# A change to a kernel

A Trainium2 kernel in raw Bass. Each change is traced through the code before it is run; then its result is given, and at the end why.

## The kernel

This version passes the check below. Parts that the changes do not touch are left out, as marked.

~~~python
import concourse.bass as bass
from concourse import mybir
from contextlib import ExitStack
F32 = mybir.dt.float32
BF16 = mybir.dt.bfloat16
U32 = mybir.dt.uint32
ALU = mybir.AluOpType
ACT = mybir.ActivationFunctionType
AX = mybir.AxisListType
P = 128
BATCH, SEQ, C = 4, 1024, 128
T = BATCH * SEQ
NT = T // P
GROUP = 512
# ... lines 15 to 20 left out
    def __init__(self, eng, sem, base=0):
        self.eng, self.sem, self.base, self.n = eng, sem, base, 0
    def link(self, ins):
        self.n += 1
        ins.then_inc(self.sem, 1)
        self.eng.wait_ge(self.sem, self.base + self.n)
def bcast(ap, n):
    return ap.unsqueeze(len(ap.shape)).to_broadcast(list(ap.shape) + [n])
class Stage:
# ... lines 30 to 37 left out
    def sb(self, name, shape, dt=F32):
        return self.ctx.enter_context(self.nc.sbuf_tensor(f"{self.name}_{name}", shape, dt))
    def ps(self, name, shape=(P, 512), dt=F32):
        return self.ctx.enter_context(self.nc.psum_tensor(f"{self.name}_{name}", list(shape), dt))
    def sem(self, name):
        self.sems.append(self.nc.alloc_semaphore(f"{self.name}_{name}"))
        return self.sems[-1]
class Norm:
    def __init__(self, nc, s, X, XN, XT, ident, banks):
        self.nc, self.X, self.XN, self.XT, self.ident, self.banks = nc, X, XN, XT, ident, banks
# ... lines 48 to 50 left out
        self.stats_done, self.var_ready, self.std_ready, self.rstd_ready, self.xn_ready, self.t_ready, self.xt_ready, self.chain = (s.sem(f"ln_{n}") for n in (
            "stats_done", "var_ready", "std_ready", "rstd_ready", "xn_ready", "t_ready", "xt_ready", "chain"))
# ... lines 53 to 100 left out
def mixer_and_top2(nc, X, XN, XT, ident, x_dram, in_proj_w, A_log, B_mat, C_mat, out_proj_w, ln_w, ln_b, gate_w, gate_b, w1, b1, w2, b2):
    DI, DS = B_mat.shape
# ... lines 103 to 106 left out
    E, H = w1.shape[0], w1.shape[2]
    HT = H // P
    NH = E * HT
# ... lines 110 to 114 left out
    LAST_TURN, NORM_IN, PROJECT, MIXED, GATES, STD, TURN_IN, LOGITS, EXP, REACH, SPREAD_W = 1, 2, 4, 9, 10, 13, 15, 18, 21, 20, 27
# ... lines 116 to 130 left out
    with Stage(nc, "mix") as s:
# ... lines 132 to 142 left out
        xs, gate, y = (s.sb(n, [P, CT, SEQ]) for n in ("xs", "gate", "y"))
        S, G = (s.sb(n, [P, NSEG, SEQ]) for n in ("S", "G"))
# ... lines 145 to 151 left out
        gw = s.sb("gw", [P, E])
# ... lines 153 to 164 left out
        lg, ex, rank, tmp = (s.sb(n, [P, TPB, E]) for n in ("lg", "ex", "rank", "tmp"))
# ... lines 166 to 171 left out
        pj, po, ph = ([s.ps(f"{n}{k}") for k in range(2)] for n in ("pj", "po", "ph"))
        acc, tr = s.ps("acc"), s.ps("tr")
        w_in, c_in, w_mm, w_copied, exp_ready, pj_mm, pj_used, scanned, y_ready = (s.sem(n) for n in (
# ... lines 175 to 179 left out
        logits_mm, shifted, ex_ready, w_ready, wt_mm, wt_copied, up_mm, relu_done, h_ready, down_mm = (s.sem(n) for n in (
# ... lines 181 to 187 left out
        with nc.Block() as block:
# ... lines 189 to 220 left out
            def _(pe):
# ... lines 222 to 231 left out
                def gates(b, k):
# ... lines 233 to 251 left out
                def logits(b):
# ... lines 253 to 307 left out
                def experts(b):
# ... lines 309 to 318 left out
                for k in range(CT):
                    last = nc.tensor.transpose(pj[1][:, k * P:(k + 1) * P], wo[:, k * P:(k + 1) * P], ident[:])
# ... lines 321 to 343 left out
            def _(act):
# ... lines 345 to 417 left out
                def experts(b):
# ... lines 419 to 488 left out
            def _(dve):
                c = Chain(dve, ch)
                tt, ts, stt, redu = nc.vector.tensor_tensor, nc.vector.tensor_scalar, nc.vector.scalar_tensor_tensor, nc.vector.tensor_reduce
                def correct(b, k, d):
# ... lines 493 to 496 left out
                    L = limS[:].rearrange("p k d -> p (k d)")[:, bass.ds(n, 1)]
# ... lines 498 to 505 left out
                def scan(b, k):
                    if k % CT == 0:
                        dve.wait_ge(pj_used, 8 * b + 4)
                    dr, ct = divmod(k, CT)
                    src = xs[:, ct] if dr == 0 else xs[:, ct, ::-1]
                    c.link(nc.vector.tensor_tensor_scan(S[:, k], decay[:].to_broadcast([P, SEQ]), src, 0.0, ALU.mult, ALU.add))
                def reaches(b):
                    dve.sem_inc(scanned, 1)
                    c.link(redu(mx[:], S[:], AX.X, ALU.max, apply_absolute_value=True))
                    for dr in range(2):
                        last = tt(reach[:, dr * CT:(dr + 1) * CT], absB[:], mx[:, dr * CT:(dr + 1) * CT].to_broadcast([P, CT, DS]), ALU.mult)
# ... lines 517 to 590 left out
                def route(b):
                    dve.wait_ge(logits_mm, b + 1)
                    c.link(tt(lg[:], po[0][:, 0:TPB * E].rearrange("p (t e) -> p t e", e=E), gb[:].unsqueeze(1).to_broadcast([P, TPB, E]), ALU.add))
                    c.link(redu(red[:], lg[:], AX.X, ALU.max))
                    tt(lg[:], lg[:], red[:].to_broadcast([P, TPB, E]), ALU.subtract).then_inc(shifted, 1)
# ... lines 596 to 600 left out
                    stt(lg[:], rank[:], 1.5, ex[:], ALU.is_lt, ALU.mult).then_inc(w_ready, 1)
# ... lines 602 to 621 left out
                for d in range(DS):
                    last = nc.vector.memset(bit[:, :, d:d + 1], float(1 << d))
# ... lines 624 to 654 left out
def relu_attention(nc, X, XN, XT, ident, Wq, Wk, Wv):
# ... lines 656 to 662 left out
    with Stage(nc, "attn") as s:
# ... lines 664 to 677 left out
        w_in, w_mm, w_copied, mask_made, wqk_ready, xb_ready, q_mm, v_mm, q_dve, q_act, v_dve, v_act = (s.sem(n) for n in (
# ... lines 679 to 686 left out
        with nc.Block() as block:
            @block.sync
            def _(sp):
                for dst, src in ((wq, Wq), (wk, Wk), (wv, Wv)):
                    sp.dma_start(dst[:], src.rearrange("h e d -> e h d")).then_inc(w_in, 16)
# ... lines 692 to 709 left out
            def _(pe):
                pe.wait_ge(w_in, 48)
                for h in range(H):
                    nc.tensor.matmul(sc[h // 4][:, (h % 4) * C:(h % 4 + 1) * C], wq[:, h], wk[:, h], start=True, stop=True)
                    last = nc.tensor.transpose(sc[2 + h // 4][:, (h % 4) * C:(h % 4 + 1) * C], wv[:, h], ident[:])
                last.then_inc(w_mm, 1)
# ... lines 716 to 820 left out
def moe_grouped(nc, X, XN, XT, ident, router_w, bias, up_w, down_w, shared_up, shared_down):
    E, I = router_w.shape[0], up_w.shape[2]
# ... lines 823 to 836 left out
    with Stage(nc, "grp") as s:
# ... lines 838 to 855 left out
        ph, lx, po, tr = ([s.ps(f"{n}{k}") for k in range(2)] for n in ("ph", "lx", "po", "tr"))
        lgb = [ph[0], ph[1], po[0], po[1], tr[1], lx[0], lx[1], tr[0]]
        rw_in, bias_in, w_in, made, rwT_mm, rwT_ready, logits_mm, sg_ready, c_ready, ct_mm, ct_ready = (s.sem(n) for n in (
# ... lines 859 to 864 left out
        with nc.Block() as block:
            @block.sync
            def _(sp):
# ... lines 868 to 871 left out
                sp.dma_start(bs[:], bias.rearrange("(a e) -> a e", a=1).to_broadcast([P, E])).then_inc(bias_in, 16)
                sp.dma_start(up[:], up_w.rearrange("e c i -> c e i")).then_inc(w_in, 16)
                sp.dma_start(down[:], down_w.rearrange("(j a) i c -> (a i) j c", a=EPT)).then_inc(w_in, 16)
                sp.dma_start(sup[:], shared_up).then_inc(w_in, 16)
                sp.dma_start(sdown[:], shared_down.rearrange("(k p) c -> p k c", p=P)).then_inc(w_in, 16)
# ... lines 877 to 894 left out
            def _(pe):
# ... lines 896 to 908 left out
                def down_product(J):
# ... lines 910 to 914 left out
                    nc.tensor.matmul(po[g % 2][:], w, h[:, J % HB], start=(j == 0), stop=(j == NJ - 1)).then_inc(down_mm, 1)
# ... lines 916 to 925 left out
                def logits(g):
# ... lines 927 to 930 left out
                    ins.then_inc(logits_mm, 1)
# ... lines 932 to 937 left out
                pe.wait_ge(w_in, 64)
# ... lines 939 to 953 left out
            def _(act):
# ... lines 955 to 969 left out
                def take_out(g):
# ... lines 971 to 973 left out
                    nc.scalar.activation(oT[:, g % 2], po[g % 2][:], ACT.Copy).then_inc(o_copied, 1)
# ... lines 975 to 978 left out
                for g in range(NG):
                    if g + 1 < NG:
                        norm.take(act, g + 1)
                    act.wait_ge(logits_mm, g + 1)
# ... lines 983 to 1093 left out
def selective_scan(nc, X, XN, XT, ident, in_proj_w, conv_w, conv_b, x_proj_w, A_log, D, out_proj_w):
# ... lines 1095 to 1098 left out
    L = 64
# ... lines 1100 to 1102 left out
    CPG = GROUP // L
    ROW = 1 + 2 * N
    with Stage(nc, "ssm") as s:
# ... lines 1106 to 1118 left out
        after = s.sb("after", [P, P])
        ones = s.sb("ones", [P, P])
# ... lines 1121 to 1124 left out
        own = s.sb("own", [P, CPG, L])
# ... lines 1126 to 1148 left out
        E = s.sb("E", [P, 2, GROUP])
# ... lines 1150 to 1158 left out
        w_in, c_in, w_mm, w_copied, wx_ready, made, padded, negA_ready = (s.sem(n) for n in (
# ... lines 1160 to 1173 left out
        with nc.Block() as block:
            @block.sync
            def _(sp):
                sp.dma_start(wi[:], in_proj_w.rearrange("(k p) c -> p k c", p=P)).then_inc(w_in, 16)
                sp.dma_start(wx[:], x_proj_w).then_inc(w_in, 16)
                sp.dma_start(wo[:], out_proj_w).then_inc(w_in, 16)
# ... lines 1180 to 1182 left out
                sp.dma_start(negA[:], A_log.rearrange("(a n) -> a n", a=1).to_broadcast([P, N])).then_inc(c_in, 16)
# ... lines 1184 to 1186 left out
            def _(pool):
# ... lines 1188 to 1190 left out
                nc.gpsimd.memset(ones[:], 1.0).then_inc(made, 1)
                nc.gpsimd.memset(halves[:], 1.0).then_inc(made, 1)
                nc.gpsimd.memset(steps[:], 1.0).then_inc(made, 1)
                nc.gpsimd.memset(own[:], 1.0).then_inc(made, 1)
# ... lines 1195 to 1219 left out
                def front(b):
# ... lines 1221 to 1223 left out
                    nc.gpsimd.tensor_tensor(VV[:], le[:].unsqueeze(1).to_broadcast([P, TPB, P]), bcast(delta[:, b % 2], P), ALU.mult).then_inc(VV_ready, 1)
                    for g in range(2):
                        pool.wait_ge(ed_done, 2 * b + g + 1)
                        nc.gpsimd.tensor_tensor(ed[:, g], ed[:, g], own[:].rearrange("p c t -> p (c t)"), ALU.mult).then_inc(own_done, 1)
# ... lines 1228 to 1242 left out
            def _(pe):
                pe.wait_ge(w_in, 48)
                for k in range(2 * CT):
                    nc.tensor.transpose(pj[0][:, k * P:(k + 1) * P], wi[:, k], ident[:])
                for k in range(CT):
                    nc.tensor.transpose(pj[1][:, k * P:(k + 1) * P], wo[:, k * P:(k + 1) * P], ident[:])
                    last = nc.tensor.transpose(sm[:, k * P:k * P + ROW], wx[:, k * P:(k + 1) * P], ident[0:ROW, 0:ROW])
                last.then_inc(w_mm, 1)
# ... lines 1251 to 1265 left out
                def front(b):
# ... lines 1267 to 1304 left out
                    nc.tensor.matmul(tp[0][:], ones[:], VV[:, 0:4].rearrange("p i t -> p (i t)"), start=True, stop=True).then_inc(inc_mm, 1)
                    pe.wait_ge(wa_done, b + 1)
                    pe.wait_ge(B_ready, b + 1)
                    nc.tensor.matmul(sm[:], ones[:], VV[:, 4:8].rearrange("p i t -> p (i t)"), start=True, stop=True).then_inc(inc_mm, 1)
# ... lines 1309 to 1468 left out
            def _(dve):
# ... lines 1470 to 1477 left out
                nc.vector.tensor_copy(wxC[:, :, 0:3 * N].rearrange("p k (a n) -> p k a n", a=3),
                                      wxT[:, :, 1 + N:].unsqueeze(2).to_broadcast([P, CT, 3, N])).then_inc(wx_ready, 2)
# ... lines 1480 to 1497 left out
                def front(b):
# ... lines 1499 to 1512 left out
                    tt(wa[:], negA[:].unsqueeze(1).to_broadcast([P, TPB, N]), bcast(sm[:, TPB * ROW:TPB * ROW + TPB], N), ALU.mult).then_inc(wa_done, 1)
                    if b:
                        dve.wait_ge(Pd_ready, b)
                    for g in range(2):
# ... lines 1517 to 1519 left out
                        tt(pa[:, :, c0 + 1:c0 + 1 + m], bcast(negA[:], m), total.unsqueeze(1).to_broadcast([P, N, m]), ALU.mult).then_inc(pa_done, 1)
# ... lines 1521 to 1523 left out
                    tt(W2[:], wa[:].unsqueeze(2).to_broadcast([P, TPB, HALF, N]), bcast(halves[:], N), ALU.mult).then_inc(W2_ready, 1)
# ... lines 1525 to 1546 left out
                def mask(b):
# ... lines 1548 to 1550 left out
                    tt(Mt[:].rearrange("p i (h t) -> p i h t", h=HALF), acc[:].rearrange("p (i t) -> p i t", t=L).unsqueeze(2).to_broadcast([P, TPB, HALF, L]),
                       le[:].rearrange("p (h t) -> p h t", h=HALF).unsqueeze(1).to_broadcast([P, TPB, HALF, L]), ALU.mult).then_inc(Mt_ready, 1)
# ... lines 1553 to 1578 left out
def capacity_route(nc, X, XN, XT, ident, router_w, idx, rows, capacity, prefetch):
    E = router_w.shape[0]
    with Stage(nc, "route") as s:
        rw = s.sb("rw", [E, C])
        rwT = s.sb("rwT", [P, E])
        lg, ex, rank, tmp, hot = (s.sb(n, [P, NT, E]) for n in ("lg", "ex", "rank", "tmp", "hot"))
# ... lines 1585 to 1587 left out
        before = s.sb("before", [P, P])
# ... lines 1589 to 1602 left out
        number = s.sb("number", [P, NT], mybir.dt.int32)
        own, first = s.sb("own", [P, NT, 1]), s.sb("first", [P, E])
        bank = [s.ps(f"bank{k}") for k in range(8)]
        rw_in, made, rwT_mm, rwT_ready, logits_mm, shifted, exp_ready, prob_ready, pb_mm, pb_ready = (s.sem(n) for n in (
# ... lines 1607 to 1611 left out
        with nc.Block() as block:
# ... lines 1613 to 1617 left out
            def _(pool):
                nc.gpsimd.memset(steep[:], 100.0).then_inc(steep_made, 1)
                nc.gpsimd.memset(before[:], LEAST).then_inc(made, 1)
                nc.gpsimd.iota(number[:], pattern=[[P, NT]], base=(E - 1) * capacity, channel_multiplier=1).then_inc(made, 1)
# ... lines 1622 to 1627 left out
            def _(pe):
# ... lines 1629 to 1631 left out
                def logits(g):
# ... lines 1633 to 1640 left out
                logits(NG - 1).then_inc(logits_mm, 1)
                pe.wait_ge(prob_ready, 1)
                for i in range(NT):
# ... lines 1644 to 1646 left out
                    nc.tensor.transpose(bank[2 + g % 2][:, k * P:(k + 1) * P], prob[:, i].to_broadcast([P, P]), ident[:]).then_inc(pb_mm, 1)
# ... lines 1648 to 1663 left out
            def _(act):
# ... lines 1665 to 1673 left out
                nc.scalar.activation(ex[:], lg[:], ACT.Exp).then_inc(exp_ready, 1)
# ... lines 1675 to 1696 left out
            def _(dve):
                c = Chain(dve, ch)
                tt, ts, stt, redu = nc.vector.tensor_tensor, nc.vector.tensor_scalar, nc.vector.scalar_tensor_tensor, nc.vector.tensor_reduce
                norm.vector(dve)
                dve.wait_ge(logits_mm, 1)
                c.link(nc.vector.tensor_copy(lg[:], bank[1][:, 0:NT * E].rearrange("p (t e) -> p t e", e=E)))
                c.link(redu(red[:], lg[:], AX.X, ALU.max))
                tt(lg[:], lg[:], red[:].to_broadcast([P, NT, E]), ALU.subtract).then_inc(shifted, 1)
# ... lines 1705 to 1741 left out
def moe_capacity(nc, X, XN, XT, ident, router_w, W1, b1, W2, b2):
    E, F = W1.shape[0], W1.shape[2]
    KT = F // P
    CAP = -(-T * 5 // (E * 4))
    TPE = CAP // P
# ... lines 1747 to 1754 left out
    with Stage(nc, "cap") as s:
# ... lines 1756 to 1763 left out
        w_in, zeroed, cleared = s.sem("w_in"), s.sem("zeroed"), s.sem("cleared")
        def prefetch(sp):
            sp.dma_start(w1[:], W1.rearrange("e c f -> c e f")).then_inc(w_in, 16)
            sp.dma_start(b1s[:], b1.rearrange("e (k p) -> p (e k)", p=P)).then_inc(w_in, 16)
            sp.dma_start(w2[:], W2.rearrange("e (k p) c -> p (e k) c", p=P)).then_inc(w_in, 16)
            sp.dma_start(b2s[:], b2.rearrange("e c -> c e")).then_inc(w_in, 16)
# ... lines 1770 to 1779 left out
        with Stage(nc, "experts") as s1:
            xe = s1.sb("xe", [P, 2, TPE, C + 1])
            place = s1.sb("place", [P, E - 1, TPE], U32)
# ... lines 1783 to 1799 left out
            with nc.Block() as block:
# ... lines 1801 to 1841 left out
                def _(pe):
# ... lines 1843 to 1875 left out
                    pe.wait_ge(w_in, 64)
# ... lines 1877 to 1892 left out
                def _(act):
                    act.wait_ge(w_in, 64)
# ... lines 1895 to 1906 left out
                def _(dve):
                    def take_in(U):
# ... lines 1909 to 1912 left out
                        if a == 0:
                            nc.vector.tensor_copy(place[:, e - 1], xe[:, e % 2, :, C]).then_inc(place_ready, 1)
# ... lines 1915 to 1927 left out
                            take_in(U + 1)
                    take_out(NU - 1)
                    for g in range(NG):
                        dve.wait_ge(back_in[g], 16)
# ... lines 1932 to 1938 stand in the diff
    F = 2 * D_
    XP = D_ + 2
    JT = SEQ // P
    HQ = 4
# ... lines 1943 to 1955 left out
    NORM = 16
    ROWS = NORM + 2 * S
    with Stage(nc, "delta") as s:
# ... lines 1959 to 1961 left out
        dots = s.sb("dots", [P, ROWS, JT, NH])
# ... lines 1963 to 1965 left out
        with Stage(nc, "wload") as s1:
# ... lines 1967 to 1970 left out
            pw = [s1.ps(f"pw{k}") for k in range(8)]
            w_in, w_mm, w_copied = s1.sem("w_in"), s1.sem("w_mm"), s1.sem("w_copied")
# ... lines 1973 to 1976 left out
            with nc.Block() as block:
                @block.sync
                def _(sp):
                    for part in range(3):
                        for h2 in range(2):
                            src = rows[:, part * D_:(part + 1) * D_, :].rearrange("(a g) o m -> g o a m", g=2)[h2]
                            sp.dma_start(wn[h2 * D_:(h2 + 1) * D_, part], src).then_inc(w_in, 16)
                    sp.dma_start(wbn[:], rows[:, 3 * D_, :]).then_inc(w_in, 16)
                    sp.dma_start(wo_n[:], W_o).then_inc(w_in, 16)
                    sp.dma_start(offset[:], ln_b.rearrange("(a c) -> a c", a=1).to_broadcast([P, C])).then_inc(offset_in, 16)
# ... lines 1987 to 1989 left out
                def _(pe):
                    pe.wait_ge(w_in, 128)
                    for part in range(3):
                        for a in range(NCH):
                            last = nc.tensor.transpose(pw[part * 2 + a // 4][:, (a % 4) * P:(a % 4 + 1) * P], wn[:, part, a], ident[:])
                    nc.tensor.transpose(pw[6][:, 0:NH], wbn[:], ident[0:NH, 0:NH]).then_inc(w_mm, 1)
                    for a in range(NCH):
                        if a == 4:
                            pe.wait_ge(w_copied, 7)
                        last = nc.tensor.transpose(pw[7 if a < 4 else 0][:, (a % 4) * P:(a % 4 + 1) * P], wo_n[:, a * P:(a + 1) * P], ident[:])
                        if a % 4 == 3:
                            last.then_inc(w_mm, 1)
# ... lines 2002 to 2027 left out
                def _(pool):
                    pool.wait_ge(offset_in, 16)
                    for g in range(NG):
                        pool.wait_ge(norm.xn_ready, (g + 1) * TPG)
                        x = X[:, g * TPG:(g + 1) * TPG]
                        nc.gpsimd.tensor_tensor(x, x, offset[:].unsqueeze(1).to_broadcast([P, TPG, C]), ALU.add).then_inc(x_moved, 1)
                    pool.wait_ge(x_moved, NG)
        XTj = XT[:].rearrange("p (t j n) -> p t j n", t=S, j=JT)
        with Stage(nc, "dots") as s1:
# ... lines 2037 to 2075 left out
            with nc.Block() as block:
# ... lines 2077 to 2122 left out
                def _(act):
# ... lines 2124 to 2136 left out
                    def sums(I, u, p):
# ... lines 2138 to 2184 left out
                def _(dve):
                    tt, stt, redu = nc.vector.tensor_tensor, nc.vector.scalar_tensor_tensor, nc.vector.tensor_reduce
# ... lines 2187 to 2203 left out
                    def norms(I):
# ... lines 2205 to 2208 left out
                        redu(dots[:, NORM:NORM + NF, j, hh * HH:(hh + 1) * HH], g[:, I % 2], AX.X, ALU.add, apply_absolute_value=True).then_inc(n_ready, 1)
                    def collect(I, u):
# ... lines 2211 to 2216 left out
                        redu(dots[:, 0:8, j, h0:h0 + HQ], fold[:].rearrange("p (n h f) -> p n h f", h=HQ, f=FW),
                             AX.X, ALU.add).then_inc(d_ready, 1)
# ... lines 2219 to 2221 left out
                    for I in range(NI):
# ... lines 2223 to 2231 left out
                        tt(dst, a, key_p[:].rearrange("p (a h f) -> p a h f", a=1, h=HQ).to_broadcast(list(a.shape)), ALU.mult).then_inc(vp_ready, 1)
# ... lines 2233 to 2237 left out
        with Stage(nc, "alg") as s1:
# ... lines 2239 to 2247 left out
            with nc.Block() as block:
# ... lines 2249 to 2252 left out
                def _(pe):
                    for i in range(NT):
                        last = nc.tensor.matmul(pb[:, i * NH:(i + 1) * NH], XT[:, i * P:(i + 1) * P], wbT[:], start=True, stop=True)
                    last.then_inc(b_mm, 1)
# ... lines 2257 to 2326 left out
        with Stage(nc, "out") as s1:
# ... lines 2328 to 2331 left out
            pv = [s1.ps(f"pv{k}") for k in range(2)]
            pt = [[s1.ps(f"pt{k}{h}") for h in range(2)] for k in range(2)]
            po, tr = s1.ps("po"), s1.ps("tr")
            gain, diag = s1.sb("gain", [P, 1]), s1.sb("diag", [P, C])
            xnT = s1.sb("xnT", [P, GROUP])
# ... lines 2337 to 2348 stand in the diff
            v_mm, v_ready, acc_first, part_ready, added, acc_ready, t_mm, lT_ready, out_mm, x_done = (s1.sem(n) for n in (
                "v_mm", "v_ready", "acc_first", "part_ready", "added", "acc_ready", "t_mm", "lT_ready", "out_mm", "x_done"))
            NPART = S * (S - 1) // 2
            with nc.Block() as block:
                @block.tensor
                def _(pe):
                    def values(j, t):
                        if j >= JT:
                            return
                        for half in range(2):
# ... lines 2359 to 2361 left out
                            nc.tensor.matmul(pv[half][:], XTj[:, t, j], wv[:, half * GROUP:(half + 1) * GROUP], start=True, stop=True).then_inc(v_mm, 1)
                    def sums(j, t):
                        n = j * S + t
                        if n >= 2:
                            pe.wait_ge(lT_ready, n - 1)
                        pe.wait_ge(acc_ready, n + 1)
                        for a in range(HD // P):
# ... lines 2369 to 2381 stand in the diff
                    def turn(j):
                        for t in range(S):
                            ins = nc.tensor.transpose(tr[:, t * P:(t + 1) * P], XN[:, t * JT + j], ident[:])
                        ins.then_inc(turned, 1)
                    def late(n):
                        j = due(n, TURN_2)
                        if j is not None:
                            pe.wait_ge(normed[1], j + 1)
                            pe.wait_ge(y_taken, j + 1)
                            turn(j)
                        j = due(n, TURN)
                        if j is not None:
                            pe.wait_ge(normed[0], j + 1)
                            pe.wait_ge(xt_ready, j)
                            turn(j)
                        j = due(n, GAIN)
                        if j is not None:
                            pe.wait_ge(xnT_ready, j + 1)
                            for t in range(S):
                                y = tr[:, t * P:(t + 1) * P]
                                nc.tensor.matmul(y, xnT[:, t * P:(t + 1) * P], diag[:], start=True, stop=False)
                                ins = nc.tensor.matmul(y, ident[:], X[:, t * JT + j], start=False, stop=True)
                            ins.then_inc(y_mm, 1)
                    for t in range(S):
# ... lines 2406 to 2411 stand in the diff
                            values(j + 1, t)
                            project(j * S + t - 1)
                            late(j * S + t)
                    for n in range(NN, LAST + S):
# ... lines 2416 to 2418 left out
                def _(act):
                    def take(j, t):
                        if j >= JT:
# ... lines 2422 to 2427 left out
                    def finish(n):
                        if not 0 <= n < NN:
# ... lines 2430 to 2432 left out
                        nc.scalar.activation(XN[:, t * JT + j], po[:, 0:C], ACT.Copy, accum_out=total[:, 0, t:t + 1]).then_inc(x_done, 1)
                    def statistics(j, second, src):
                        c.link(nc.scalar.activation(negm[:, second], total[:, second], ACT.Copy, scale=-1.0 / C))
                        for t in range(S):
                            ins = nc.scalar.activation(square[:, t], src[:, t * JT + j], ACT.Square, bias=negm[:, second, t:t + 1],
# ... lines 2438 to 2440 left out
                    def normalise(j, second, src):
                        act.wait_ge(factors_ready[second], j + 1)
                        for t in range(S):
                            ins = nc.scalar.activation(XN[:, t * JT + j], src[:, t * JT + j], ACT.Identity,
                                                       bias=move[:, second, t:t + 1], scale=rstd[:, second, t:t + 1])
                        ins.then_inc(normed[second], 1)
                    def late(n):
                        j = due(n, NORM_2)
# ... lines 2449 to 2451 left out
                        if j is not None:
                            act.wait_ge(turned, 2 * j + 2)
                            nc.scalar.activation(XTj[:, :, j], tr[:].rearrange("p (t n) -> p t n", t=S), ACT.Copy).then_inc(xt_ready, 1)
                        j = due(n, STATS)
                        if j is not None:
                            act.wait_ge(x_done, S * (j + 1))
                            statistics(j, 0, XN)
                        j = due(n, NORM)
                        if j is not None:
                            normalise(j, 0, XN)
                        j = due(n, TURN)
                        if j is not None:
                            act.wait_ge(turned, 2 * j + 1)
                            nc.scalar.activation(xnT[:], tr[:], ACT.Copy).then_inc(xnT_ready, 1)
                        j = due(n, GAIN)
                        if j is not None:
                            act.wait_ge(y_mm, j + 1)
                            for t in range(S):
                                ins = nc.scalar.activation(X[:, t * JT + j], tr[:, t * P:(t + 1) * P], ACT.Copy, accum_out=total[:, 1, t:t + 1])
# ... lines 2471 to 2477 left out
                    for j in range(JT):
# ... lines 2479 to 2489 left out
                    for n in range(NN, LAST + S):
                        finish(n - 1)
                        late(n)
                    act.wait_ge(xt_ready, JT)
# ... lines 2494 to 2499 stand in the diff
                @block.vector
                def _(dve):
                    tt = nc.vector.tensor_tensor
                    def factors(n):
                        for second, at in enumerate((NORM, NORM_2)):
                            j = due(n, at)
                            if j is not None:
# ... lines 2507 to 2512 left out
                    for j in range(JT):
                        for t in range(S):
# ... lines 2515 to 2529 left out
                                    dve.wait_ge(added, j * (NPART - S + 1) + (t - 1) * (t - 2) // 2 + r - 1)
                                dve.wait_ge(part_ready, k)
                                ins = tt(acc[:, n % 2], acc[:, n % 2], part[:, r - 1], ALU.add)
                                ins.then_inc(added if r < t else acc_ready, 1)
# ... lines 2534 to 2548 stand in the diff
        row = s.sb("row", [P, NT])
        own = s.sb("own", [P, P])
        order = s.sb("order", [P, 1])
        left = s.sb("left", [ROWS, 2, SEQ])
        best = s.sb("best", [ROWS, TAKEN])
# ... lines 2554 to 2567 stand in the diff
                nc.gpsimd.memset(ones[:], 1.0).then_inc(made, 1)
                for e in range(E):
# ... lines 2570 to 2579 stand in the diff
                    nc.tensor.matmul(sums_[:, 0:ROWS], ones[:], own_sum[:].rearrange("p b e -> p (b e)"), start=True, stop=True).then_inc(sums_mm, 1)
                pe.wait_ge(vp_ready, 1)
                for t in range(TPB):
                    ins = nc.tensor.transpose(vt[t // TPG][0:ROWS, (t % TPG) * P:(t % TPG + 1) * P], vp[:, t].rearrange("p b e -> p (b e)"), ident[:])
                    if t % TPG == TPG - 1:
                        ins.then_inc(vt_mm, 1)
                pe.wait_ge(spot_ready, 1)
                nc.tensor.transpose(ct[:, 0:ROWS], spot_f[:], ident[0:ROWS, 0:ROWS]).then_inc(chosen_mm, 1)
            @block.scalar
            def _(act):
                for h in range(2):
                    act.wait_ge(vt_mm, h + 1)
                    nc.scalar.activation(left[:, 0, h * GROUP:(h + 1) * GROUP], vt[h][0:ROWS, :], ACT.Copy).then_inc(left_ready, 1)
            @block.vector
# ... lines 2594 to 2607 stand in the diff
                    dve.wait_ge(sums_mm, it + 1)
                    c.link(nc.vector.reciprocal(col[:], sums_[:, 0:ROWS].rearrange("p (b e) -> p b e", e=E)))
                    c.link(tt(v4, v4, col[:].unsqueeze(2).to_broadcast([P, BATCH, TPB, E]), ALU.mult))
                    c.link(redu(row[:], v[:], AX.X, ALU.add))
# ... lines 2612 to 2617 stand in the diff
                    nc.vector.max(top, left[:, k % 2]).then_inc(best_ready, 1)
                    dve.wait_ge(best_ready, k + 1)
                    if k + 1 < TAKEN // EIGHT:
                        nc.vector.match_replace(left[:, (k + 1) % 2], top, left[:, k % 2], -1.0).then_inc(left_ready, 1)
                    c.link(nc.vector.max_index(spot[:, k * EIGHT:(k + 1) * EIGHT], top, left[:, k % 2]))
                    if k + 1 < TAKEN // EIGHT:
                        dve.wait_ge(left_ready, k + 3)
                ts(spot_f[:], spot[:], 1.0, None, ALU.add).then_inc(spot_ready, 1)
# ... lines 2626 to 2632 stand in the diff
    TPB = SEQ // P
    ROWS = BATCH * E
    PAIRS = TPB // 2
    RPP = E // PAIRS
    OB = 4
# ... lines 2638 to 2649 stand in the diff
        key, taken = (s.sb(n, [P, NT, E]) for n in ("key", "taken"))
        rowm = s.sb("rowm", [P, NT, 1])
        rk = s.ps("rank")
        po = [[s.ps(f"po{k}{h}") for h in range(E // EPB)] for k in range(SETS)]
        out_mm, vec_added, part_ready, pool_added, ch, fold, x_out, hit_ready, rank_mm, coef_ready = (s.sem(n) for n in (
            "out_mm", "vec_added", "part_ready", "pool_added", "vector_chain", "fold", "x_out", "hit_ready", "rank_mm", "coef_ready"))
        with nc.Block() as block:
            @block.sync
            def _(sp):
                for g in range(NG):
                    sp.wait_ge(vec_added, (g + 1) * TPG // 2)
                    sp.wait_ge(pool_added, (g + 1) * TPG // 2)
                    sp.dma_start(out_dram[:, g * TPG:(g + 1) * TPG], X[:, g * TPG:(g + 1) * TPG]).then_inc(x_out, 16)
                sp.wait_ge(x_out, 16 * NG)
            @block.tensor
            def _(pe):
                def ranks(b, lo):
                    for r in range(b * E + lo, b * E + lo + RPP):
                        pe.wait_ge(hit_ready, r + 1)
                        for t in range(TPB):
                            i = (b * TPB + t) * E + r % E
                            ins = nc.tensor.matmul(rk[:, i:i + 1], hit[:, r % OB, t * P:(t + 1) * P], order_b[:], start=True, stop=True)
                        ins.then_inc(rank_mm, 1)
                def outputs(i):
# ... lines 2674 to 2680 left out
                    for h in range(E // EPB):
                        ins = nc.tensor.matmul(po[i % SETS][h][:], XT[:, i * P:(i + 1) * P],
                                               w[:, h * EPB:(h + 1) * EPB].rearrange("p e c -> p (e c)"), start=True, stop=True)
                    ins.then_inc(out_mm, 1)
                pe.wait_ge(w_in, 16)
# ... lines 2686 to 2719 left out
            def _(dve):
                c = Chain(dve, ch)
                tt, ts, stt, redu = nc.vector.tensor_tensor, nc.vector.tensor_scalar, nc.vector.scalar_tensor_tensor, nc.vector.tensor_reduce
                def hits(b, lo, n):
                    for r in range(b * E + lo, b * E + lo + n):
                        if r >= OB:
                            dve.wait_ge(rank_mm, r - OB + 1)
                        ts(hit[:, r % OB], place[:], chosen[:, r:r + 1], None, ALU.is_equal).then_inc(hit_ready, 1)
                def coefficients(b):
                    own = slice(b * TPB, (b + 1) * TPB)
                    rank = rk[:, b * TPB * E:(b + 1) * TPB * E].rearrange("p (t e) -> p t e", e=E)
                    dve.wait_ge(rank_mm, (b + 1) * E)
                    c.link(ts(taken[:, own], rank, 0.5, None, ALU.is_gt))
                    c.link(stt(key[:, own], rank, float(E), number[:].unsqueeze(1).to_broadcast([P, TPB, E]), ALU.mult, ALU.add))
                    c.link(tt(key[:, own], key[:, own], taken[:, own], ALU.mult))
                    c.link(redu(rowm[:, own], key[:, own], AX.X, ALU.max))
                    c.link(tt(key[:, own], key[:, own], rowm[:, own].to_broadcast([P, TPB, E]), ALU.is_equal))
                    c.link(tt(key[:, own], key[:, own], taken[:, own], ALU.mult))
                    tt(coef[:, own], key[:, own], v[:, own], ALU.mult).then_inc(coef_ready, 1)
                hits(0, 0, E)
                coefficients(0)
                for k in range(NT // 2):
# ... lines 2742 to 2747 left out
                    for e in range(E):
                        o = po[i % SETS][e // EPB][:, (e % EPB) * C:(e % EPB + 1) * C]
# ... lines 2750 to 2756 left out
                dve.wait_ge(vec_added, NT // 2)
def program(nc, in_, out):
    s = Stage(nc, "all")
    with s:
        X = s.sb("x", [P, NT, C])
# ... lines 2762 to 2767 stand in the diff
        with nc.Block() as block:
            @block.gpsimd
            def _(pool):
                nc.gpsimd.memset(ident[:], 0.0).then_inc(made, 1)
                pool.wait_ge(made, 1)
# ... lines 2773 to 2775 left out
        def args(prefix, names):
            return [in_[f"{prefix}_{n}"] for n in names.split()]
        RUN = {
            'L0': lambda: mixer_and_top2(nc, X, XN, XT, ident, x_dram, *args("L0_attn", "in_proj_w A_log B_mat C_mat out_proj_w ln_w ln_b"),
                                         *args("L0_ffn", "gate_w gate_b w1 b1 w2 b2")),
            'L1a': lambda: relu_attention(nc, X, XN, XT, ident, *args("L1_attn", "Wq Wk Wv")),
# ... lines 2782 to 2789 stand in the diff
def kernel(**inputs):
    import numpy as _np
    import concourse.bacc as _bacc
    from concourse import mybir as _mybir
    from concourse.bass_utils import run_bass_kernel_spmd as _run
    nc = _bacc.Bacc("TRN2", target_bir_lowering=False, num_devices=1)
    arrays, in_ = {}, {}
    for name, value in inputs.items():
        a = _np.ascontiguousarray(value)
        arrays[f"in_{name}_dram"] = a
        in_[name] = nc.dram_tensor(f"in_{name}_dram", a.shape, _mybir.dt.from_np(a.dtype), kind="ExternalInput").ap()
    out = nc.dram_tensor("out_dram", inputs["L0_attn_x"].shape, _mybir.dt.from_np(_np.dtype("float32")), kind="ExternalOutput").ap()
# ... lines 2802 to 2804 left out
    return r.results[0]["out_dram"]
~~~

## The check

Each version is built for the chip and then run in the instruction-level simulator with its race detector on. The run must end, and the outputs must be finite and agree with the reference within bounds. A version can fail by a data race, a semaphore race, a deadlock, NaN or inf, wrong values, a read of memory that it has not written, or a refusal by the build. The simulator fills memory that was never written with NaN and refuses most reads of bytes that still belong to an earlier tile.

## Change 1, to the kernel above

~~~diff
--- before.py
+++ after.py
@@ -1932,7 +1932,7 @@
                         xt_ = X[:, g * TPG:(g + 1) * TPG]
                         nc.vector.tensor_tensor(xt_, XN[:, g * TPG:(g + 1) * TPG], xt_, ALU.add).then_inc(x_added, 1)
                     dve.wait_ge(x_added, NG)
-def delta_rule(nc, X, XN, XT, ident, W_qkvb, W_o, ln_g, ln_b):
+def delta_rule(nc, X, XN, XT, ident, W_qkvb, W_o, ln_g, ln_b, gate_w, gates):
     S = BATCH
     D_ = 64
     NH = W_o.shape[1] // D_
@@ -2337,12 +2337,16 @@
             square = s1.sb("square", [P, S, C])
             total, spread, negm, dev, rstd, move = (s1.sb(n, [P, 2, S]) for n in ("total", "spread", "negm", "dev", "rstd", "move"))
             eps = s1.sb("eps", [P, 1])
+            E = gate_w.shape[1]
+            gw = s1.sb("gw", [P, E])
+            logits = po[:, GROUP - NT * E:].rearrange("p (i e) -> p i e", e=E)
+            gw_in, logits_mm = s1.sem("gw_in"), s1.sem("logits_mm")
             affine_in, consts, diag_ready, ach, turned, xnT_ready, y_mm, y_taken, xt_ready, fch = (s1.sem(n) for n in (
                 "affine_in", "consts", "diag_ready", "act_chain", "turned", "xnT_ready", "y_mm", "y_taken", "xt_ready", "factor_chain"))
             std_ready, factors_ready, normed = ([s1.sem(f"{n}{k}") for k in range(2)] for n in ("std_ready", "factors_ready", "normed"))
             NN = JT * S
             LAST = NN + 9
-            STATS, NORM, TURN, GAIN, NORM_2, TURN_2 = 4, 7, 8, 9, 11, 12
+            STATS, NORM, TURN, GAIN, NORM_2, TURN_2, GATES = 4, 7, 8, 9, 11, 12, 13
             def due(n, at):
                 j, k = divmod(n - at, S)
                 return j if k == 0 and 0 <= j < JT else None
@@ -2369,13 +2373,25 @@
                             ins = nc.tensor.transpose(pt[t % 2][a // 4][:, (a % 4) * P:(a % 4 + 1) * P],
                                                       acc[:, n % 2].rearrange("p h d -> p (h d)")[:, a * P:(a + 1) * P], ident[:])
                         ins.then_inc(t_mm, 1)
+                    def gate(n):
+                        j = due(n, GATES)
+                        if j is not None:
+                            pe.wait_ge(xt_ready, j + 1)
+                            for t in range(S):
+                                ins = nc.tensor.matmul(logits[:, t * JT + j], XTj[:, t, j], gw[:], start=True, stop=True)
+                            ins.then_inc(logits_mm, 1)
                     def project(n):
-                        if not 0 <= n < NN:
+                        if n < 0:
+                            return
+                        if n >= NN:
+                            pe.wait_ge(x_done, NN)
+                            gate(n)
                             return
                         j, t = divmod(n, S)
                         pe.wait_ge(lT_ready, n + 1)
                         if n:
                             pe.wait_ge(x_done, n)
+                        gate(n)
                         for a in range(HD // P):
                             nc.tensor.matmul(po[:, 0:C], lT[:, n % 2, a], woT[:, a], start=(a == 0), stop=False)
                         nc.tensor.matmul(po[:, 0:C], ident[:], XN[:, t * JT + j], start=False, stop=True).then_inc(out_mm, 1)
@@ -2406,6 +2422,7 @@
                         values(0, t)
                     pe.wait_ge(h_in, 16)
                     pe.wait_ge(diag_ready, 1)
+                    pe.wait_ge(gw_in, 16)
                     for j in range(JT):
                         for t in range(S):
                             sums(j, t)
@@ -2494,6 +2511,7 @@
                 @block.sync
                 def _(sp):
                     sp.dma_start(gain[:], ln_g.rearrange("(c a) -> c a", a=1)).then_inc(affine_in, 16)
+                    sp.dma_start(gw[:], gate_w).then_inc(gw_in, 16)
                 @block.gpsimd
                 def _(pool):
                     nc.gpsimd.memset(eps[:], LN_EPS).then_inc(consts, 1)
@@ -2534,15 +2552,16 @@
                             factors(n)
                     for n in range(NN, LAST + S):
                         factors(n)
-def sinkhorn_places(nc, XT, ident, gate_w, v, chosen, place, order_b, number, experts, w, w_in):
-    E = gate_w.shape[1]
+                    dve.wait_ge(logits_mm, JT)
+                    c.link(nc.vector.tensor_scalar(gates[:], logits, 1e-6, None, ALU.max))
+def sinkhorn_places(nc, ident, v, chosen, place, order_b, number, experts, w, w_in):
+    E = experts.shape[0]
     TPB = SEQ // P
     TAKEN = SEQ // E
     ITERS = 8
     ROWS = BATCH * E
     EIGHT = 8
     with Stage(nc, "sink") as s:
-        gw = s.sb("gw", [P, E])
         ones = s.sb("ones", [P, P])
         vp = s.sb("vp", [P, TPB, BATCH, E])
         own_sum, col = s.sb("own_sum", [P, BATCH, E]), s.sb("col", [P, BATCH, E])
@@ -2554,14 +2573,13 @@
         spot = s.sb("spot", [ROWS, TAKEN], U32)
         spot_f = s.sb("spot_f", [ROWS, TAKEN])
         vt = [s.ps(f"vt{h}") for h in range(2)]
-        lg, sums_, ct = s.ps("logits"), s.ps("sums"), s.ps("chosenT")
-        gw_in, made, logits_mm, own_ready, sums_mm, vt_mm, left_ready, spot_ready, chosen_mm = (s.sem(n) for n in (
-            "gw_in", "made", "logits_mm", "own_ready", "sums_mm", "vt_mm", "left_ready", "spot_ready", "chosen_mm"))
+        sums_, ct = s.ps("sums"), s.ps("chosenT")
+        made, own_ready, sums_mm, vt_mm, left_ready, spot_ready, chosen_mm = (s.sem(n) for n in (
+            "made", "own_ready", "sums_mm", "vt_mm", "left_ready", "spot_ready", "chosen_mm"))
         best_ready, vp_ready, chosen_ready, ch = (s.sem(n) for n in ("best_ready", "vp_ready", "chosen_ready", "vector_chain"))
         with nc.Block() as block:
             @block.sync
             def _(sp):
-                sp.dma_start(gw[:], gate_w).then_inc(gw_in, 16)
                 sp.dma_start(w[:], experts.rearrange("e c f -> c e f")).then_inc(w_in, 16)
             @block.gpsimd
             def _(pool):
@@ -2570,10 +2588,6 @@
                     nc.gpsimd.memset(number[:, e:e + 1], e + 1.0).then_inc(made, 1)
             @block.tensor
             def _(pe):
-                pe.wait_ge(gw_in, 16)
-                for i in range(NT):
-                    last = nc.tensor.matmul(lg[:, i * E:(i + 1) * E], XT[:, i * P:(i + 1) * P], gw[:], start=True, stop=True)
-                last.then_inc(logits_mm, 1)
                 pe.wait_ge(made, 1)
                 for it in range(ITERS):
                     pe.wait_ge(own_ready, it + 1)
@@ -2594,14 +2608,6 @@
             def _(dve):
                 c = Chain(dve, ch)
                 tt, ts, redu = nc.vector.tensor_tensor, nc.vector.tensor_scalar, nc.vector.tensor_reduce
-                dve.wait_ge(made, 1 + E)
-                c.link(nc.vector.tensor_tensor_scan(place[:], ones[:, 0:1].to_broadcast([P, SEQ]), ones[:, 0:1].to_broadcast([P, SEQ]),
-                                                    0.0, ALU.mult, ALU.add))
-                c.link(tt(own[:], ident[:], place[:, 0:P], ALU.mult))
-                c.link(redu(order[:], own[:], AX.X, ALU.add))
-                c.link(nc.vector.tensor_copy(order_b[:], order[:]))
-                dve.wait_ge(logits_mm, 1)
-                c.link(ts(v[:], lg[:, 0:NT * E].rearrange("p (t e) -> p t e", e=E), 1e-6, None, ALU.max))
                 v4 = v[:].rearrange("p (b t) e -> p b t e", b=BATCH)
                 for it in range(ITERS):
                     redu(own_sum[:], v[:].rearrange("p (b t) e -> p b e t", b=BATCH), AX.X, ALU.add).then_inc(own_ready, 1)
@@ -2612,6 +2618,12 @@
                     c.link(nc.vector.reciprocal(row[:], row[:]))
                     c.link(tt(v[:], v[:], bcast(row[:], E), ALU.mult))
                 nc.vector.tensor_copy(vp[:], v[:].rearrange("p (b t) e -> p t b e", b=BATCH)).then_inc(vp_ready, 1)
+                dve.wait_ge(made, 1 + E)
+                c.link(nc.vector.tensor_tensor_scan(place[:], ones[:, 0:1].to_broadcast([P, SEQ]), ones[:, 0:1].to_broadcast([P, SEQ]),
+                                                    0.0, ALU.mult, ALU.add))
+                c.link(tt(own[:], ident[:], place[:, 0:P], ALU.mult))
+                c.link(redu(order[:], own[:], AX.X, ALU.add))
+                c.link(nc.vector.tensor_copy(order_b[:], order[:]))
                 dve.wait_ge(left_ready, 2)
                 for k in range(TAKEN // EIGHT):
                     top = best[:, k * EIGHT:(k + 1) * EIGHT]
@@ -2626,7 +2638,7 @@
                 dve.wait_ge(chosen_mm, 1)
                 nc.vector.tensor_copy(chosen[:], ct[:, 0:ROWS]).then_inc(chosen_ready, 1)
                 dve.wait_ge(chosen_ready, 1)
-def sinkhorn_experts(nc, X, XN, XT, ident, out_dram, gate_w, experts):
+def sinkhorn_experts(nc, X, XN, XT, ident, out_dram, v, experts):
     E = experts.shape[0]
     EPB = GROUP // C
     SETS = 3
@@ -2638,12 +2650,11 @@
     with Stage(nc, "exp") as s:
         w = s.sb("w", [P, E, C])
         w_in = s.sem("w_in")
-        v = s.sb("v", [P, NT, E])
         chosen = s.sb("chosen", [P, ROWS])
         place = s.sb("place", [P, SEQ])
         order_b = s.sb("order_b", [P, 1], BF16)
         number = s.sb("number", [P, E])
-        sinkhorn_places(nc, XT, ident, gate_w, v, chosen, place, order_b, number, experts, w, w_in)
+        sinkhorn_places(nc, ident, v, chosen, place, order_b, number, experts, w, w_in)
         coef = s.sb("coef", [P, NT, E])
         part = s.sb("part", [P, 2, E * C])
         hit = s.sb("hit", [P, OB, SEQ], BF16)
@@ -2762,6 +2773,7 @@
         XN = s.sb("xn", [P, NT, C])
         XT = s.sb("xt", [P, T])
         ident = s.sb("ident", [P, P])
+        gates = s.sb("gates", [P, NT, in_["L3_ffn_gate_w"].shape[1]])
         made = s.sem("made")
         x_dram = in_["L0_attn_x"].rearrange("b (t p) c -> p (b t) c", p=P)
         out_dram = out.rearrange("b (t p) c -> p (b t) c", p=P)
@@ -2782,8 +2794,8 @@
             'L1f': lambda: moe_grouped(nc, X, XN, XT, ident, *args("L1_ffn", "router_w correction_bias up_w down_w shared_up_w shared_down_w")),
             'L2a': lambda: selective_scan(nc, X, XN, XT, ident, *args("L2_attn", "in_proj_w conv_w conv_b x_proj_w A_log D out_proj_w")),
             'L2f': lambda: moe_capacity(nc, X, XN, XT, ident, *args("L2_ffn", "router_w W1 b1 W2 b2")),
-            'L3a': lambda: delta_rule(nc, X, XN, XT, ident, *args("L3_attn", "W_qkvb W_o ln_g ln_b")),
-            'L3f': lambda: sinkhorn_experts(nc, X, XN, XT, ident, out_dram, *args("L3_ffn", "gate_w experts")),
+            'L3a': lambda: delta_rule(nc, X, XN, XT, ident, *args("L3_attn", "W_qkvb W_o ln_g ln_b"), in_["L3_ffn_gate_w"], gates),
+            'L3f': lambda: sinkhorn_experts(nc, X, XN, XT, ident, out_dram, gates, *args("L3_ffn", "experts")),
         }
         for name in STAGES:
             RUN[name]()
~~~

### Trace

1. Hunks in the diff's order.
- `delta_rule` gains `gate_w, gates`.
- The out stage gains `E`, SBUF `gw`, the view `logits = po[:, GROUP - NT * E:]`, semaphores `gw_in` and `logits_mm`, and `GATES` = 13.
- PE gains `gate(n)`; `project(n)` calls it and no longer returns at once for n >= NN.
- PE waits `gw_in` 16 before its main loop; sync loads `gw`.
- DVE ends with a wait on `logits_mm` and a `tensor_scalar` from `logits` into `gates`.
- `sinkhorn_places` loses `XT`, `gate_w`, `gw`, bank `lg`, two semaphores, a DMA, the logits matmuls and their DVE read; the `place`/`order_b` block moves after `vp`.
- `sinkhorn_experts` takes `v` as an argument and loses its own `v`.
- `program` allocates `gates` and passes it to both.

2. Shapes of the view. `po` has 512 fp32 columns, one bank. NT = 4096/128 = 32. E is not printed as a number; `RPP = E // PAIRS` with PAIRS = 4 and `EPB` = 4 make 8 the natural size. Then NT*E = 256 and `logits` is columns 256 to 511, while `project` uses 0 to 127. The two would overlap only for E above 12, and the unchanged loads of E*C weights and of ROWS = 4*E onto partitions (at most 128, so E at most 32) do not settle it alone. However, `rk[:, i:i + 1]` with i up to 4*TPB*E-1 and `identity` slices fit 8 well. Disjoint at 8.

3. Is the matmul legal and the right product? `XTj[:, t, j]` is [128, 128] from the layout `(t j n)`, that is tokens of tile t*JT+j, and `gw` is [128, E]. The product lands in `logits[:, t * JT + j]`, [128, E] in PSUM. The removed code used tile i with `XT[:, i * P:(i + 1) * P]`; i = t*8+j is the same tile and slot. Values match.

4. Who writes `gw`, and is it ordered? `sp.dma_start(gw[:], gate_w).then_inc(gw_in, 16)` is the only increment; `pe.wait_ge(gw_in, 16)` stands before the loop, so before any `gate`. The full 16 means all data landed.

5. Who writes the `XT` columns that `gate` reads? ACT's `nc.scalar.activation(XTj[:, :, j], tr[:]...).then_inc(xt_ready, 1)`, one per j, in order on one engine. `gate` waits `xt_ready` j+1 before touching column block j. The copy carries the normed final `XN`, which `turn(j)` transposed after `normed[1]`. No later writer of that block is printed.

6. Can that wait hang? Trips: `gate` for j = 0 fires in `project(13)`, called in PE step 14, since the loop calls `project(j * S + t - 1)`. PE issues the second turn for j = 0 in `late(12)`, step 12, and ACT makes the copy in its own step 12. ACT's `finish(11)` there needs `out_mm` from `project(11)`, issued at PE step 12. So nothing ACT needs lies beyond PE step 12.
Middle trip, j = 4: `project(29)` in step 30; the second turn is at n = 28. Same gap of two steps. In addition PE's own `pe.wait_ge(xt_ready, j)` for `TURN` at step 12 already waits for xt_ready 1, so the new wait is usually met.

7. Tail. NN = 32, LAST = 41, and the tail loop runs n = 32 to 44. Its body lines are left out; since `project(31)` has to be issued there and the old guard covered 0..NN-1, a `project(n - 1)` call fits the gap, but it is not visible. With it, `project` sees 31 to 43. `due(n, 13)` gives j = 5, 6, 7 at n = 33, 37, 41, all covered. `logits_mm` then reaches 8 = JT.
`pe.wait_ge(x_done, NN)` first appears for `project(32)`, in step 33. ACT raises x_done to 32 in `finish(31)`, in its step 32, after `out_mm` 32 from PE step 32. No cycle. For j = 7 the second turn is at n = 40, before step 42.

8. PSUM bank conflict on `po`? ACT reads `po[:, 0:C]` in `finish` and increments `x_done`. `gate(n)` comes after `pe.wait_ge(x_done, n)`, and x_done n means finishes 0 to n-1 are complete; the next `finish(n)` needs `out_mm` n+1, raised by the last matmul of the project group, after the gate matmuls. The Trainium skill's PSUM page says matmuls start and complete in program order, so that increment also covers them. In the tail x_done 32 has ended all ACT reads. No conflict arises on the bank.

9. Does `start=True` break accumulation in the same bank? The PSUM page says such a matmul clears the written-bits of the whole 2 KiB bank, so an open group would lose its partial sum. Is a group open when `gate` runs? The project group opens at a == 0 and closes with the `ident` matmul, `stop=True`, within one call; `gate(n)` stands before it. So none is open. Conversely the next project's first matmul clears the bits of the logits columns, but the page says bytes not written keep their data, readable by VectorE. Each logits column is written once by a start matmul, so nothing accumulates on it.

10. The final DVE read. `dve.wait_ge(logits_mm, JT)` with the eight increments of one engine; after the eighth, PE and ACT touch `po` no more. `tensor_scalar` from one PSUM input to SBUF fp32 is legal. All 32 tiles by E columns have been written (8 values of j times 4 of t). `c.link` makes DVE wait for its completion before the block ends.
Is `c` defined in this DVE body? Only `tt` is printed at its top. `fch` is made as "factor_chain" in the passing code, and ACT likewise uses `c.link` without a printed definition, so a `Chain(dve, fch)` in lines 2507 to 2512 or 2515 to 2529 is plausible, but the line is left out. This stays open as a small risk.

11. `sinkhorn_places` start. The first DVE instruction is the `redu` over `v`, which is `gates`, written and waited for in the earlier block. DVE no longer waits `made` there; does anything in the iterations need it? `ones` is read by PE after `pe.wait_ge(made, 1)`. Pool issues `ones` first, before the `number` memsets, on an engine whose queue is strict FIFO, so the first increment is that of `ones`, and its own completion on all eight cores raises it. DVE reads only `v`, `own_sum`, `sums_`, `col`, `row` there.

12. The moved block. `dve.wait_ge(made, 1 + E)` still precedes the scan that reads `ones`. `place`, `own`, `order`, `order_b` are written through `c.link` each, so each waits for the one before. Their printed readers, `hits` and `ranks`, sit in a later block. The `vp` copy before it reads only `v`, which nothing later in the block writes. The chain counter only changes order, and each link waits for its own new value. The wait on `left_ready` 2 stays in front of the first `max`.

13. Removed waits and names. The `gw_in` and `logits_mm` waits in this function go together with their increments. `ts` is still used for `spot_f`, and `E` now comes from `experts.shape[0]`. The call lists match: `sinkhorn_places(nc, ident, v, chosen, ...)` and `args("L3_ffn", "experts")` give one array. `coef` reads `v[:, own]`, the balanced values, as before.

14. Space. `gates` holds NT*E*4 = 1024 bytes per partition at E = 8 through every stage; `v` of the same size leaves the last one. The totals of other stages cannot be formed from the printed lines. PSUM in the out stage is unchanged at 2+4+2 = 8 banks.

15. Forecast. No fault is found in the printed lines. The riskiest new access is the gate matmul in the bank that ACT drains, closed by `pe.wait_ge(x_done, n)` and by standing before the group opens. Residual doubt: the unprinted `c`, the unprinted tail body, and SBUF room in other stages. A pass is expected.

Verdict before the run: it passes the check (chance of passing: 86 in 100).

### Result

The version passed the check.

## Why change 1 passed

A near version failed with a data race:

~~~text
PsumBankConflict: PSUM bank conflict (core 0): Activation READ(out_po) and the earlier PE WRITE(out_po) both use PSUM bank 6, partitions 0-31, and nothing orders them: the earlier instruction is PE instruction #4556 and engine Activation is only synchronized with PE instructions through #4552.
Prior Instruction I-21567 :  PE Matmult out=[dt.float32@out_po_set+448:[[512, 128], [1, 8]]] in=[dt.float32@out_gw_set:[[8, 128], [1, 8]], dt.float32@all_xt_set+3072:[[4096, 128], [1, 128]]] start_tensor_calc=True stop_tensor_calc=True tile_size=(128, 128) tile_position=(0, 0)  update:S[out_logits_mm]++1
[cut]
~~~

From that version to this one:

~~~diff
--- before.py
+++ after.py
@@ -2374,6 +2374,17 @@
                                                       acc[:, n % 2].rearrange("p h d -> p (h d)")[:, a * P:(a + 1) * P], ident[:])
                         ins.then_inc(t_mm, 1)
+                    def gate(n):
+                        j = due(n, GATES)
+                        if j is not None:
+                            pe.wait_ge(xt_ready, j + 1)
+                            for t in range(S):
+                                ins = nc.tensor.matmul(logits[:, t * JT + j], XTj[:, t, j], gw[:], start=True, stop=True)
+                            ins.then_inc(logits_mm, 1)
                     def project(n):
-                        if not 0 <= n < NN:
+                        if n < 0:
+                            return
+                        if n >= NN:
+                            pe.wait_ge(x_done, NN)
+                            gate(n)
                             return
                         j, t = divmod(n, S)
@@ -2381,4 +2392,5 @@
                         if n:
                             pe.wait_ge(x_done, n)
+                        gate(n)
                         for a in range(HD // P):
                             nc.tensor.matmul(po[:, 0:C], lT[:, n % 2, a], woT[:, a], start=(a == 0), stop=False)
@@ -2389,10 +2401,4 @@
                         ins.then_inc(turned, 1)
                     def late(n):
-                        j = due(n, GATES)
-                        if j is not None:
-                            pe.wait_ge(xt_ready, j + 1)
-                            for t in range(S):
-                                ins = nc.tensor.matmul(logits[:, t * JT + j], XTj[:, t, j], gw[:], start=True, stop=True)
-                            ins.then_inc(logits_mm, 1)
                         j = due(n, TURN_2)
                         if j is not None:
~~~

The easiest place to break is bank `po`. ACT drains columns 0 to 127 with `po[:, 0:C]`, while the new matmuls write 256 to 511 of the same bank. Disjoint columns do not help: the PSUM skill page makes the unit bank × quadrant, and the message reports a bank conflict.

In the passing code `gate(n)` stands after `pe.wait_ge(x_done, n)`, so earlier drains have ended, and before the group whose last matmul raises `out_mm`. Matmuls complete in order, so the next drain follows the gate matmuls too. Past the last group, `pe.wait_ge(x_done, NN)` does the work. No accumulation group is open at that point either, so `start=True` spoils no partial sum.

The near version made these matmuls in `late(n)`, after `project(j * S + t - 1)` had raised `out_mm`. ACT could then read while they wrote. The message fits: offset 448 = 256 + 24·8 is tile 24 (t = 3, j = 0), the matmul that raises `logits_mm`. ACT is ordered only through #4552, likely the `out_mm` matmul of `project(12)`. #4556 is four later, likely the last of the four gate matmuls.

On a chip. No chip run of this version is shown, and a pass in the simulator leaves that open.

The trace in hindsight. The forecast was right, and step 8 decided it, with step 9 for the written-bits. Step 11 is false in "DVE reads only `v`, `own_sum`": DVE writes `own_sum`, and PE's matmul reads it. Step 12 is false in "Their printed readers, `hits` and `ranks`, sit in a later block": the `tt` into `own` reads `place`, the `redu` reads `own` and the copy reads `order` in the same block, each ordered by `c.link`. Neither changes the verdict.

Step 2 guessed E = 8; the message's `[1, 8]` confirms it. Left-out lines carried step 6 (ACT's copy in its step 12), step 7 (the tail call), step 8 (the wait in `finish`) and step 10 (`c`). The pass settles the doubts over `c`, the tail and SBUF room.

To carry over. When matmuls are added to spare columns of a PSUM bank that another engine drains, check that they follow the wait for the last drain and precede the matmul whose increment releases the next one. Check also that no accumulation group is open in that bank.
